# A change to a kernel

A Trainium2 kernel in raw Bass. Each change is traced through the code before it is run; then its result is given, and at the end why.

## The inputs

From the reference program:

~~~python
kernel_name = 'mk_seq_postln_d1_jaxref_r8_ce12b5'
_drawn_inputs = setup_inputs
def setup_inputs(seed: int=0):
    np.random.seed(seed)
    _w = jnp.asarray
    def _L0_attn_setup():
        import jax, jax.numpy as jnp
        import numpy as np
        LN_EPS = 1e-05
        DENOM_EPS = 1e-06
        NUM_HEADS = 16
        def _layer_norm(x, gamma, beta):
            mu = jnp.mean(x, axis=-1, keepdims=True)
            var = jnp.mean(jnp.square(x - mu), axis=-1, keepdims=True)
            return (x - mu) * jax.lax.rsqrt(var + LN_EPS) * gamma + beta
        key = jax.random.key(seed)
        k1, k2, k3 = jax.random.split(key, 3)
        B, L, D = (4, 512, 128)
        x = jax.random.normal(k1, (B, L, D), dtype=jnp.float32)
        gamma = jnp.ones((D,), dtype=jnp.float32)
        beta = jnp.zeros((D,), dtype=jnp.float32)
        Wqkv = jax.random.normal(k2, (D, 3 * D), dtype=jnp.float32) / np.sqrt(D)
        Wout = jax.random.normal(k3, (D, D), dtype=jnp.float32) / np.sqrt(D)
        return {'x': x, 'gamma': gamma, 'beta': beta, 'Wqkv': Wqkv, 'Wout': Wout}
    _L0_attn_in = _L0_attn_setup()
    def _L0_ffn_setup():
        import jax, jax.numpy as jnp
        import numpy as np
        B, S, D, E, F = (2, 256, 128, 14, 256)
        key = jax.random.key(seed)
        k = jax.random.split(key, 4)
        h = jax.random.normal(k[0], (B, S, D), dtype=jnp.float32)
        router_w = jax.random.normal(k[1], (D, E), dtype=jnp.float32) * 0.02
        w1 = jax.random.uniform(k[2], (E, D, F), dtype=jnp.float32, minval=-1.0, maxval=1.0) * float(np.sqrt(6.0 / D))
        w2 = jax.random.uniform(k[3], (E, F, D), dtype=jnp.float32, minval=-1.0, maxval=1.0) * float(np.sqrt(6.0 / F))
        b1 = jnp.zeros((E, F), dtype=jnp.float32)
        b2 = jnp.zeros((E, D), dtype=jnp.float32)
        return {'h': h, 'router_w': router_w, 'w1': w1, 'b1': b1, 'w2': w2, 'b2': b2}
    _L0_ffn_in = _L0_ffn_setup()
    _d = {'L0_attn_x': _L0_attn_in['x'], 'L0_attn_gamma': _L0_attn_in['gamma'], 'L0_attn_beta': _L0_attn_in['beta'], 'L0_attn_Wqkv': _L0_attn_in['Wqkv'], 'L0_attn_Wout': _L0_attn_in['Wout'], 'L0_ffn_router_w': _L0_ffn_in['router_w'], 'L0_ffn_w1': _L0_ffn_in['w1'], 'L0_ffn_b1': _L0_ffn_in['b1'], 'L0_ffn_w2': _L0_ffn_in['w2'], 'L0_ffn_b2': _L0_ffn_in['b2']}
    _x0 = _d['L0_attn_x']
    _d['L0_attn_x'] = jax.random.normal(jax.random.fold_in(jax.random.key(seed), 1), (2, 1024, 128), dtype=_x0.dtype)
    del _x0
    return _d
def setup_inputs(seed=0):
    import zlib
    import numpy as np
    out = dict(_drawn_inputs(seed))
    spreads = {'L0_attn_gamma': (1.0, 0.6),
     'L0_attn_beta': (0.0, 0.1),
     'L0_ffn_b1': (0.0, 0.784),
     'L0_ffn_b2': (0.0, 0.769)}
    factors = {}
    for name, (base, spread) in spreads.items():
        noise = np.random.default_rng([zlib.crc32(name.encode()), seed]).standard_normal(out[name].shape)
        drawn = base * np.exp(spread * noise) if base else spread * noise
        out[name] = jnp.asarray(drawn.astype(out[name].dtype))
    for name, factor in factors.items():
        out[name] = (out[name] * factor).astype(out[name].dtype)
    return out
~~~

## The kernel

This version passes the check below. Parts that the changes do not touch are left out, as marked.

~~~python
from contextlib import ExitStack
import concourse.bass as bass
from concourse import mybir
F32 = mybir.dt.float32
BF16 = mybir.dt.bfloat16
F16 = mybir.dt.float16
I32 = mybir.dt.int32
ALU = mybir.AluOpType
ACT = mybir.ActivationFunctionType
AX = mybir.AxisListType.X
P = 128
D = 128
H, HD = 16, 8
E, F = 14, 256
B, S = 2, 1024
NT = B * S // P
C = 4
NC = NT // C
CB = NC // B
JB = S // P
FC = F // P
ROW = D + 1
# ... lines 23 to 25 left out
U = 4
NP = NT + E - 1
TE = NT + 1
DL = D + E
# ... lines 30 to 38 left out
def build(nc, x, gamma, beta, wqkv, wout, router_w, w1, b1, w2, b2, out):
    with ExitStack() as ctx:
        def sb(name, shape, dt=F32):
            return ctx.enter_context(nc.sbuf_tensor(name, shape, dt))
        def ps(name, shape):
            return ctx.enter_context(nc.psum_tensor(name, shape, F32))
        def sem(name):
            return ctx.enter_context(nc.semaphore(name))
        x1_rows = nc.dram_tensor("x1_rows", [B * S, ROW], F32, kind="Internal").ap()
        out_rows = out.rearrange("b s d -> (b s) d")
        ident = sb("ident", [P, P])
        before = sb("before", [P, P], BF16)
        ones = sb("ones", [P, P], BF16)
# ... lines 52 to 63 left out
        wqkv_sb = sb("wqkv_sb", [P, 3 * D])
        wqkv_g = sb("wqkv_g", [P, 2, D])
        wk_r = sb("wk_r", [P, DL])
        wo_r = sb("wo_r", [P, DL])
        wo_t = sb("wo_t", [P, D])
        rw_sb = sb("rw_sb", [P, E])
        averages = sb("averages", [P, P])
        one_row = sb("one_row", [1, P])
        eps_row = sb("eps_row", [1, C * H])
# ... lines 73 to 81 stand in the diff
        w2_sb = sb("w2_sb", [P, E, FC, D])
        b2_rows = sb("b2_rows", [E, D])
# ... lines 84 to 90 left out
        mv2 = sb("mv2", [P, NT, 2])
        ve = sb("ve", [P, NT])
        ve2 = sb("ve2", [P, NT])
# ... lines 94 to 99 stand in the diff
        xn_t = sb("xn_t", [P, NT, P])
        q_exp = sb("q_exp", [P, NT * P])
        q_pos = sb("q_pos", [P, NT * P])
        q_t = sb("q_t", [P, NT, P])
# ... lines 104 to 109 left out
        ks_h = sb("ks_h", [P, B, H])
        kv_t = sb("kv_t", [P, B, D])
        m_sb = sb("m_sb", [P, B, DL])
        rden = sb("rden", [P, NT, H])
# ... lines 114 to 116 left out
        pre = sb("pre", [P, NT, D])
        rows = sb("rows", [P, NT, ROW])
# ... lines 119 to 140 left out
        step_row = sb("step_row", [1, 32], I32)
# ... lines 142 to 153 left out
        ps_t = ps("ps_t", [P, C, P])
        ps_r = ps("ps_r", [P, C * P])
        ps_q = ps("ps_q", [P, C * P])
        ps_k = ps("ps_k", [P, C, 2 * P])
# ... lines 158 to 165 stand in the diff
        ps_sum = ps_a[:, 0:D + 1]
        ps_at = ps_a[:, 132:132 + D]
# ... lines 168 to 174 stand in the diff
        ps_xt = [ps_t[:, 0, :], ps_r[:, 0:P]]
        ps_h = [ps_q[:, 0:FC * P].rearrange("p (c n) -> p c n", c=FC),
                ps_k[:, 2, 0:FC * P].rearrange("p (c n) -> p c n", c=FC)]
        ps_y = [ps_o[:, 0, 0:D], ps_o[:, 2, 0:D]]
        x_in = [sem(f"x_in{c}") for c in range(NC)]
# ... lines 180 to 195 stand in the diff
        xt_ps, xt_ok = sem("xt_ps"), sem("xt_ok")
        q_ps, k_ps = sem("q_ps"), sem("k_ps")
        q_act, k_act, from_x_ok = sem("q_act"), sem("k_act"), sem("from_x_ok")
# ... lines 199 to 202 left out
        den_ps, rden_ok, wide_ok, rt_ps, qs_ok = sem("den_ps"), sem("rden_ok"), sem("wide_ok"), sem("rt_ps"), sem("qs_ok")
        wo_ps, pre_ok, lg_ok = sem("wo_ps"), sem("pre_ok"), sem("lg_ok")
        x1_ok = sem("x1_ok")
# ... lines 206 to 210 left out
        count_ok, row_ps, steps_ok = sem("count_ok"), sem("row_ps"), sem("steps_ok")
# ... lines 212 to 214 left out
        px_ps, px_ok = sem("px_ps"), sem("px_ok")
        h_ps, hid_ok, y_ps, y_free = sem("h_ps"), sem("hid_ok"), sem("y_ps"), sem("y_free")
        y_ok, st3_ok, mv3_ok = sem("y_ok"), sem("st3_ok"), sem("mv3_ok")
        w1_cur_in = [sem(f"w1_cur_in{k}") for k in range(U)]
# ... lines 219 to 226 stand in the diff
                                                            skip_runtime_bounds_check_because=KNOWN)[1]
        def tile_of(j, e):
# ... lines 229 to 231 left out
        def _(sp):
            def load_x(c):
                b, h = c // CB, c % CB
                src = x[b].rearrange("(p j) d -> p j d", j=JB)[:, C * h:C * h + C, :]
                sp.dma_start(x_sb[:, C * c:C * c + C, :], src).then_inc(x_in[c], 16)
            load_x(0)
            load_x(1)
# ... lines 239 to 245 stand in the diff
            sp.wait_ge(b2k_zero, 1)
            for i in range(3):
                sp.dma_start(b2_k[i:i + 1, :], b2_part[:, i, :]).then_inc(b2k_in, 16)
            def store_x1(c):
                b, h = c // CB, c % CB
                sp.wait_ge(x1_ok, C * c + C)
                sp.wait_ge(weight_ok, c + 1)
                dst = x1_rows.rearrange("(b p j) d -> b p j d", b=B, j=JB)[b][:, C * h:C * h + C, :]
                sp.dma_start(dst, rows[:, C * c:C * c + C, :]).then_inc(x1_out, 16)
            def load_w1(j):
                if j >= U:
                    sp.wait_ge(hid_ok, 2 * (j - U) + 2)
                sp.dma_start(w1_cur[:, j % U, :],
                             w1_sb[:, bass.ds(e[j], 1), :].rearrange("p a n -> p (a n)")).then_inc(w1_cur_in[j % U], 16)
            for c in range(NC):
                store_x1(c)
            sp.wait_ge(w1_in, 16)
            sp.wait_ge(b1_ok, 1)
            sp.wait_ge(steps_ok, 1)
            e = experts(sp)
            for j in range(NP):
                load_w1(j)
# ... lines 268 to 273 stand in the diff
                               pattern=[[-1, P]], channel_multiplier=1).then_inc(pool_c, 1)
            pool.memset(before[:], 1.0).then_inc(pool_c, 1)
# ... lines 276 to 282 stand in the diff
                               pattern=[[-HD, H]], channel_multiplier=1).then_inc(pool_c, 1)
            pool.wait_ge(pool_c, P_HM1)
            pool.affine_select(out=head_mask[:], in_=head_mask[:], compare_op=ALU.is_ge, fill=0.0, base=HD - 1,
                               pattern=[[HD, H]], channel_multiplier=-1).then_inc(pool_c, 1)
            pool.iota(prio_i[:], pattern=[[-1, E]], base=E, channel_multiplier=0).then_inc(pool_c, 1)
            pool.iota(step_i[:], pattern=[[-1, E]], base=0, channel_multiplier=1).then_inc(pool_c, 1)
            pool.iota(slot_i[:], pattern=[[P, NT]], base=0, channel_multiplier=1).then_inc(pool_c, 1)
            pool.iota(col_i[:], pattern=[[1, P]], base=0, channel_multiplier=0).then_inc(pool_c, 1)
            for b in range(B):
                t = pool.iota(token_i[:, b * JB:(b + 1) * JB], pattern=[[1, JB]], base=b * S, channel_multiplier=JB)
# ... lines 293 to 302 stand in the diff
                pool.tensor_tensor(out_, in_, exponent[:, 0:in_.shape[1]], ALU.pow).then_inc(done, 1)
            def rstd_1(c):
                pool.wait_ge(ve_ok, c + 1)
                power(rstd[:, C * c:C * c + C], ve[:, C * c:C * c + C], rstd_ok)
            def rstd_2(c):
                pool.wait_ge(ve2_ok, c + 1)
                power(rstd2[:, C * c:C * c + C], ve2[:, C * c:C * c + C], rstd2_ok)
            def norm1(c):
                pool.wait_ge(x_in[c], 16)
                pool.wait_ge(shift_ok, c + 1)
                for t in range(C * c, C * c + C):
                    pool.tensor_scalar(xn[:, t, 0:D], x_sb[:, t, :], rstd[:, t:t + 1], shift[:, t:t + 1],
                                       ALU.mult, ALU.add).then_inc(xn_ok, 1)
            pool.wait_ge(pool_c, P_EXPONENT)
            rstd_1(0)
            rstd_1(1)
            norm1(1)
            rstd_1(2)
# ... lines 321 to 338 stand in the diff
            stored = 0
            for j in range(NP + 3):
# ... lines 341 to 344 left out
                for t in applied_at(j):
                    stored += 1
                    pool.wait_ge(y_ok, stored)
                    pool.indirect_dma_start(out_rows, bass.IndirectOffsetOnAxis(ap=source[:, t:t + 1], axis=0),
                                            res[:, t, :], None, bounds_check=last_token,
# ... lines 350 to 374 stand in the diff
            def xt(c):
                act.wait_ge(xt_ps, c + 1)
                act.copy(xn_t[:, C * c:C * c + C, :], ps_t[:]).then_inc(xt_ok, 1)
            def q(c):
# ... lines 379 to 385 stand in the diff
                o = slice(C * c, C * c + C)
                act.wait_ge(k_ps, c + 1)
                act.activation(k_exp[:, o, :], ps_k[:, :, 0:D], ACT.Exp).then_inc(k_act, 1)
                act.activation(k_pos[:, o, :], ps_k[:, :, 0:D], ACT.Relu).then_inc(k_act, 1)
            def sums(b):
                act.wait_ge(sum_ps, b + 1)
                act.copy(a_sb[:, b, :], ps_sum).then_inc(sum_ok, 1)
            def sums_t(b):
                act.wait_ge(at_ps, b + 1)
                act.copy(at_sb[:, b, :], ps_at).then_inc(at_ok, 1)
                act.copy(ks_row[:, b, :], ps_ksr).then_inc(at_ok, 1)
            def heads_out(b):
                act.wait_ge(m_ps, b + 1)
                act.copy(m_sb[:, b, :], ps_m).then_inc(m_ok, 1)
            def widen(c):
                o = slice(c * C * P, (c + 1) * C * P)
                act.wait_ge(rden_ok, c + 1)
                act.copy(q_exp[:, o].rearrange("p (a e) -> p a e", e=HD),
                         rden[:, C * c:C * c + C, :].rearrange("p i h -> p (i h)").unsqueeze(2)
                         .to_broadcast([P, C * H, HD])).then_inc(wide_ok, 1)
            def eexp(c):
# ... lines 407 to 442 stand in the diff
            def gelu(j, k):
                act.wait_ge(h_ps, j + 1)
                for c in range(FC):
                    act.activation(hid[:, k, c, :], ps_h[j % 2][:, c, :], ACT.Gelu,
                                   bias=w1_cur[:, k, F + c:F + c + 1]).then_inc(hid_ok, 1)
# ... lines 448 to 456 left out
        def _(dve):
            links = [0]
            def link(ins):
                links[0] += 1
                ins.then_inc(dve_s, 1)
                dve.wait_ge(dve_s, links[0])
# ... lines 463 to 468 left out
            dve.wait_ge(pool_c, P_TOKENS)
# ... lines 470 to 473 left out
            dve.tensor_scalar(far[:], step_i[:], float(NT - 1), float(4 * NT), ALU.is_ge,
                              ALU.mult).then_inc(consts_ok, 1)
# ... lines 476 to 483 stand in the diff
                for t in ts:
                    last = dve.bn_stats(stats[:, t, :], x_sb[:, t, :])
                link(last)
                for t in ts:
                    last = dve.bn_aggr(mv[:, t, :], stats[:, t, :])
                link(last)
                dve.tensor_scalar(ve[:, C * c:C * c + C], mv[:, C * c:C * c + C, 1], LN_EPS, None,
                                  ALU.add).then_inc(ve_ok, 1)
            def shift1(c):
                o = slice(C * c, C * c + C)
                dve.wait_ge(rstd_ok, c + 1)
                dve.scalar_tensor_tensor(out=shift[:, o], in0=mv[:, o, 0], scalar=-1.0, in1=rstd[:, o],
                                         op0=ALU.mult, op1=ALU.mult).then_inc(shift_ok, 1)
                dve.scalar_tensor_tensor(out=std2[:, o], in0=ve[:, o], scalar=2.0, in1=rstd[:, o],
                                         op0=ALU.mult, op1=ALU.mult).then_inc(std2_ok, 1)
            def router_centre():
                dve.wait_ge(mean_ps, 1)
                dve.tensor_tensor(wk_r[:, D:DL], rw_sb[:], ps_mean, ALU.subtract).then_inc(rc_ok, 1)
# ... lines 502 to 517 stand in the diff
                link(dve.tensor_tensor(b2_rest[:, 0, :], b2_rows[:], b2_part[:, 0, :], ALU.subtract))
                link(dve.tensor_copy(b2_part[:, 1, :], b2_rest[:, 0, :]))
                link(dve.tensor_tensor(b2_rest[:, 1, :], b2_rest[:, 0, :], b2_part[:, 1, :], ALU.subtract))
                dve.tensor_copy(b2_part[:, 2, :], b2_rest[:, 1, :]).then_inc(b2_split, 1)
                dve.memset(b2_k[:].bitcast(I32), 0).then_inc(b2k_zero, 1)
            def elu_q(c):
                o = slice(c * C * P, (c + 1) * C * P)
                dve.wait_ge(q_act, 2 * c + 2)
                dve.scalar_tensor_tensor(out=q_t[:, C * c:C * c + C, :].rearrange("p i n -> p (i n)"), in0=q_exp[:, o],
                                         scalar=1.0, in1=q_pos[:, o], op0=ALU.min, op1=ALU.add).then_inc(q_ok, 1)
            def elu_k(c):
                o = slice(C * c, C * c + C)
                dve.wait_ge(k_act, 2 * c + 2)
                dve.scalar_tensor_tensor(out=k_sb[:, o, :], in0=k_exp[:, o, :], scalar=1.0, in1=k_pos[:, o, :],
                                         op0=ALU.min, op1=ALU.add).then_inc(k_ok, 1)
            def logits_x(c):
                o = slice(C * c, C * c + C)
                dve.wait_ge(std2_ok, c + 1)
                dve.tensor_tensor(from_x[:, o, :], ps_k[:, :, D:DL], std2[:, o].unsqueeze(2).to_broadcast([P, C, E]),
                                  ALU.mult).then_inc(from_x_ok, 1)
            def key_sums(b):
                dve.wait_ge(sum_ok, b + 1)
                dve.tensor_scalar(ks_h[:, b, :], head_mask[:], a_sb[:, b, D:D + 1], None, ALU.mult).then_inc(ks_ok, 1)
            def own_heads(b):
                dve.wait_ge(kvt_ps, b + 1)
                dve.tensor_tensor(kv_t[:, b, :], ps_kvt, blocks[:].rearrange("p h e -> p (h e)"),
# ... lines 544 to 555 stand in the diff
                dve.tensor_tensor(lg[:, o, :], ps_o[:, :, D:DL], from_x[:, o, :], ALU.add).then_inc(lg_ok, 1)
                dve.scalar_tensor_tensor(out=pre[:, o, :], in0=x_sb[:, o, :], scalar=2.0, in1=ps_o[:, :, 0:D],
                                         op0=ALU.mult, op1=ALU.add).then_inc(pre_ok, 1)
            def stats2_(c):
                ts = range(C * c, C * c + C)
                dve.wait_ge(pre_ok, c + 1)
                for t in ts:
                    last = dve.bn_stats(stats2[:, t, :], pre[:, t, :])
                link(last)
                for t in ts:
                    last = dve.bn_aggr(mv2[:, t, :], stats2[:, t, :])
                link(last)
                dve.tensor_scalar(ve2[:, C * c:C * c + C], mv2[:, C * c:C * c + C, 1], LN_EPS, None,
                                  ALU.add).then_inc(ve2_ok, 1)
            def route(c):
                o = slice(C * c, C * c + C)
                prio_b = prio[:].unsqueeze(1).to_broadcast([P, C, E])
                top_b = top[:, o].unsqueeze(2).to_broadcast([P, C, E])
                dve.wait_ge(lg_ok, c + 1)
                link(dve.tensor_reduce(top[:, o], lg[:, o, :], AX, ALU.max))
                link(dve.tensor_tensor(is_top[:], lg[:, o, :], top_b, ALU.is_equal))
                link(dve.tensor_tensor(ranked[:], is_top[:], prio_b, ALU.mult))
                link(dve.tensor_reduce(first[:, o], ranked[:], AX, ALU.max))
                first_b = first[:, o].unsqueeze(2).to_broadcast([P, C, E])
                dve.tensor_tensor(lower[:, o, :], first_b, prio_b, ALU.is_gt).then_inc(lower_ok, 1)
                dve.tensor_tensor(chosen[:, o, :], prio_b, first_b, ALU.is_equal).then_inc(chosen_ok, 1)
                link(dve.tensor_tensor(below[:, o, :], lg[:, o, :], top_b, ALU.subtract))
# ... lines 583 to 588 stand in the diff
                o = slice(C * c, C * c + C)
                dve.wait_ge(eexp_ok, c + 1)
                link(dve.tensor_reduce(e_sum[:, o], e_exp[:, o, :], AX, ALU.add))
                dve.reciprocal(rows[:, o, D], e_sum[:, o]).then_inc(weight_ok, 1)
            def place():
                dve.wait_ge(rk_ps, NC)
                link(dve.tensor_tensor(place_m[:], ps_rank[:, 0:NT, :], chosen[:], ALU.mult))
                with nc.allow_low_precision(reason="places are whole numbers below 2**24"):
                    link(dve.tensor_reduce(place_i[:], place_m[:], AX, ALU.add))
# ... lines 598 to 612 left out
            def sources():
                dve.wait_ge(src_ps, 1)
                dve.tensor_copy(source[:], ps_src).then_inc(source_ok, 1)
            def owned():
                link(dve.tensor_tensor(after_b[:, :, 0:E], begin_i[:].unsqueeze(1).to_broadcast([P, NT, E]),
                                       slot_no[:].unsqueeze(2).to_broadcast([P, NT, E]), ALU.is_le))
                link(dve.tensor_tensor(owner[:], after_b[:, :, 0:E], after_b[:, :, 1:E + 1], ALU.subtract))
# ... lines 620 to 622 left out
            for t in range(C):
                dve.tensor_scalar(xn[:, t, 0:D], x_sb[:, t, :], mv[:, t, 0:1], rstd[:, t:t + 1],
                                  ALU.subtract, ALU.mult).then_inc(xn_ok, 1)
            shift1(0)
# ... lines 627 to 691 stand in the diff
            def weighted(t):
                dve.wait_ge(acc_in[t], 16)
                dve.tensor_scalar(share[:, t, :], owner[:, t, :], acc[:, t, D:D + 1], None,
                                  ALU.mult).then_inc(share_ok, 1)
            def add(j):
# ... lines 697 to 701 left out
                dve.scalar_tensor_tensor(out=tile, in0=ps_y[j % 2],
                                         scalar=share[:].rearrange("p t e -> p (t e)")[:, bass.ds(tile_of(j, e) * E + e[j], 1)],
                                         in1=tile, op0=ALU.mult, op1=ALU.add).then_inc(y_free, 1)
# ... lines 705 to 728 left out
        def _(pe):
            def mm(o, l, r, start=True, stop=True):
                return pe.matmul(o, l, r, start=start, stop=stop)
            def tr_x(c):
                pe.wait_ge(xn_ok, C * c + C)
                if c:
                    pe.wait_ge(xt_ok, c)
                for i in range(C):
                    last = pe.transpose(ps_t[:, i, :], xn[:, C * c + i, 0:D], ident[:])
                last.then_inc(xt_ps, 1)
# ... lines 739 to 749 left out
            def weights_bias():
                beta_col = vec_cols[:, E * FC + 1:E * FC + 2]
                pe.wait_ge(vec_ok, 1)
                pe.wait_ge(wqkv_in, 16)
                mm(ps_bkv, beta_col.to_broadcast([P, P]), wqkv_sb[:, D:3 * D]).then_inc(bias_ps, 1)
                mm(ps_bq, wqkv_sb[:, 0:D], beta_col).then_inc(bias_ps, 1)
            def proj_q(c):
                pe.wait_ge(xt_ok, c + 1)
                pe.wait_ge(wg_ok, 2)
                if c:
                    pe.wait_ge(q_act, 2 * c)
                mm(ps_q[:], wqkv_g[:, 0, :], xn_t[:, C * c:C * c + C, :].rearrange("p i n -> p (i n)")).then_inc(q_ps, 1)
            def proj_k(c):
                pe.wait_ge(xt_ok, c + 1)
                if c:
                    pe.wait_ge(from_x_ok, c)
                    pe.wait_ge(k_act, 2 * c)
# ... lines 767 to 776 stand in the diff
            def sum_k(c):
                if c == 0:
                    pe.wait_ge(x_ones, 1)
                elif c == CB:
                    pe.wait_ge(m_ok, 1)
                pe.wait_ge(k_ok, c + 1)
                for t in range(C * c, C * c + C):
                    last = mm(ps_sum, k_sb[:, t, :], xn[:, t, :], t % JB == 0, t % JB == JB - 1)
                if c % CB == CB - 1:
                    last.then_inc(sum_ps, 1)
            def turn_sums(b):
                pe.wait_ge(sum_ok, b + 1)
                pe.transpose(ps_at, a_sb[:, b, 0:D], ident[:])
                pe.transpose(ps_ksr, a_sb[:, b, D:D + 1], ident[:]).then_inc(at_ps, 1)
# ... lines 791 to 797 stand in the diff
                pe.wait_ge(kvt_ok, b + 1)
                pe.wait_ge(wor_ok, 1)
                mm(ps_m, kv_t[:, b, :], wo_r[:]).then_inc(m_ps, 1)
# ... lines 801 to 819 stand in the diff
                pe.wait_ge(m_ok, c // CB + 1)
# ... lines 821 to 823 left out
                for i in range(C):
                    last = mm(ps_o[:, i, 0:DL], qs_t[:, C * c + i, :], m_sb[:, c // CB, :])
                last.then_inc(wo_ps, 1)
            def ranks(c):
                pe.wait_ge(lower_ok, c + 1)
                pe.wait_ge(chosen_ok, c + 1)
                if c == 0:
                    pe.wait_ge(k_act, 2 * NC)
                    pe.wait_ge(from_x_ok, NC)
                for t in range(C * c, C * c + C):
                    mm(ps_rank, ones[:], lower[:, t:t + 1, :].to_broadcast([P, TE, E]), t == 0, False)
                    if t + 1 < NT:
                        mm(ps_rank[:, t + 1:NT, :], ones[:], chosen[:, t:t + 1, :].to_broadcast([P, NT - 1 - t, E]),
                           False, False)
                mm(ps_rank[:, C * c:C * c + C, :], before[:], chosen[:, C * c:C * c + C, :],
                   False, c == NC - 1).then_inc(rk_ps, 1)
            def invert():
                pe.wait_ge(ids_ok, 1)
                pe.wait_ge(m_ok, B)
                for t in range(NT):
# ... lines 844 to 898 stand in the diff
                if t >= 2:
                    pe.wait_ge(px_ok, t - 1)
                pe.transpose(ps_xt[t % 2], acc[:, t, 0:D], ident[:]).then_inc(px_ps, 1)
            def hidden(j):
                pe.wait_ge(px_ok, min(j, NT - 1) + 1)
                pe.wait_ge(w1_cur_in[j % U], 16 * (j // U) + 16)
                tile = xs_t[:, bass.ds(tile_of(j, e), 1), :].rearrange("p a n -> p (a n)")
                for c in range(FC):
                    last = mm(ps_h[j % 2][:, c, :], w1_cur[:, j % U, c * P:(c + 1) * P], tile)
                last.then_inc(h_ps, 1)
            def output(j):
# ... lines 910 to 912 left out
                for c in range(FC):
                    mm(ps_y[j % 2], hid[:, j % U, c, :], w2_sb[:, bass.ds(e[j], 1), c, :].rearrange("p a n -> p (a n)"),
                       c == 0, False)
                mm(ps_y[j % 2], ones[:], b2_k[:, bass.ds(e[j] * D, D)], False, True).then_inc(y_ps, 1)
            pe.wait_ge(steps_ok, 1)
# ... lines 918 to 924 stand in the diff
                if j + 1 < NP:
# ... lines 926 to 944 left out
~~~

## The check

Each version is built for the chip and then run in the instruction-level simulator with its race detector on. The run must end, and the outputs must be finite and agree with the reference within bounds. A version can fail by a data race, a semaphore race, a deadlock, NaN or inf, wrong values, a read of memory that it has not written, or a refusal by the build. The simulator fills memory that was never written with NaN and refuses most reads of bytes that still belong to an earlier tile. The race detector takes semaphore waits and drains, with what follows from them, as order. Queue order serves between TensorE's matmuls and transposes, except in the row-tile case below; on another engine it does not order a compute instruction's write after an earlier compute instruction's read, whatever the distance. It also counts as data races, when nothing orders them, two engines on one PSUM bank and 32-partition quadrant, reads included; two matmuls from different row tiles of one tiling mode into one bank and quadrant; and two Pool instructions in which different Q7 cores both read or both write the same 16 partitions, the cores being counted from each operand's start partition. A wait on an engine's compute instruction covers its earlier compute instructions. Most reads of SBUF or PSUM bytes last written under another tensor's name are refused, padding included.

## Change 1, to the kernel above

~~~diff
--- before.py
+++ after.py
@@ -73,9 +73,8 @@
         blocks = sb("blocks", [P, H, HD])
         bq = sb("bq", [P, 1])
         bv = sb("bv", [1, D])
-        bk_rest = sb("bk_rest", [P, 2, D])
-        bk_part = sb("bk_part", [P, 2, D], BF16)
-        bk_k = sb("bk_k", [P, DL], BF16)
+        bk_row = sb("bk_row", [1, 2, DL])
+        nothing = sb("nothing", [P, 240], BF16)
         vec_rows = sb("vec_rows", [E * FC + 2, P])
         vec_cols = sb("vec_cols", [P, E * FC + 2])
         w1_sb = sb("w1_sb", [P, E, WB])
@@ -94,6 +93,7 @@
         rstd = sb("rstd", [P, NT])
         shift = sb("shift", [P, NT])
         rstd2 = sb("rstd2", [P, NT])
+        shift2 = sb("shift2", [P, NT])
         exponent = sb("exponent", [P, C])
         std2 = sb("std2", [P, NT])
         xn = sb("xn", [P, NT, D + 1])
@@ -158,8 +158,8 @@
         ps_a = ps("ps_a", [P, 512])
         ps_o = ps("ps_o", [P, C, 2 * P])
         ps_vec = ps_a[:, 0:E * FC + 2]
-        ps_mean = ps_o[:, 0, 0:E]
-        ps_wot = ps_o[:, 2, 0:D]
+        ps_mean = ps_k[:, 0, 0:E]
+        ps_wot = ps_o[:, 1, 0:D]
         ps_wor = ps_o[:, 0, 0:E]
         ps_bkv = ps_r[:, 0:2 * D]
         ps_bq = ps_r[:, 2 * D:2 * D + 1]
@@ -168,7 +168,8 @@
         ps_ksr = ps_a[0:1, 260:260 + D]
         ps_kvt = ps_a[:, 0:D]
         ps_m = ps_a[:, 132:132 + DL]
-        ps_den = ps_r[:, 0:C * H]
+        def r_of(c):
+            return ps_q if c == 2 else ps_r
         ps_rank = ps_k[:, 0:2, :].rearrange("p i n -> p (i n)")[:, 0:TE * E].rearrange("p (t e) -> p t e", e=E)
         ps_src = ps_a[:, 0:NT]
         ps_row = ps_t[0:1, 1, 0:32]
@@ -180,16 +181,16 @@
         vec_in, wqkv_in, wout_in, rw_in = sem("vec_in"), sem("wqkv_in"), sem("wout_in"), sem("rw_in")
         w1_in, w2_in, b2_in, b2k_in = sem("w1_in"), sem("w2_in"), sem("b2_in"), sem("b2k_in")
         pool_c = sem("pool_c")
-        x_ones = sem("x_ones")
+        x_ones, filler_ok = sem("x_ones"), sem("filler_ok")
         mean_ps, rc_ok = sem("mean_ps"), sem("rc_ok")
         wot_ps, wot_ok, wor_ps, wor_ok = sem("wot_ps"), sem("wot_ok"), sem("wor_ps"), sem("wor_ok")
-        wg_ok, bias_ps, bias_ok, bk_ok, bk_zero = sem("wg_ok"), sem("bias_ps"), sem("bias_ok"), sem("bk_ok"), sem("bk_zero")
+        wg_ok, bias_ps, bias_ok, bk_zero = sem("wg_ok"), sem("bias_ps"), sem("bias_ok"), sem("bk_zero")
         vec_ps, vec_ok, b1_ok = sem("vec_ps"), sem("vec_ok"), sem("b1_ok")
         consts_ok = sem("consts_ok")
         b2_split, b2k_zero = sem("b2_split"), sem("b2k_zero")
         dve_s = sem("dve_s")
         ve_ok, rstd_ok = sem("ve_ok"), sem("rstd_ok")
-        ve2_ok, rstd2_ok = sem("ve2_ok"), sem("rstd2_ok")
+        ve2_ok, rstd2_ok, shift2_ok = sem("ve2_ok"), sem("rstd2_ok"), sem("shift2_ok")
         ve3_ok, rstd3_ok = sem("ve3_ok"), sem("rstd3_ok")
         shift_ok, std2_ok = sem("shift_ok"), sem("std2_ok")
         xn_ok = sem("xn_ok")
@@ -219,8 +220,8 @@
         out_in = sem("out_in")
         block = ctx.enter_context(nc.Block())
         N_CONSTS = 7
-        (P_IDENT0, P_IDENT, P_BEF0, P_BEFORE, P_ONES, P_HM0, P_HM1, P_HEAD, P_PRIO, P_STEP, P_SLOT, P_COL,
-         P_TOKENS, P_EXPONENT, P_AVERAGES, P_ONE_ROW, P_EPS_ROW, P_BLOCKS) = range(1, 19)
+        (P_IDENT0, P_IDENT, P_BEF0, P_BEFORE, P_ONE_ROW, P_HM0, P_HM1, P_HEAD, P_PRIO, P_STEP, P_SLOT, P_COL,
+         P_TOKENS, P_EXPONENT, P_AVERAGES, P_EPS_ROW, P_BLOCKS) = range(1, 18)
         def experts(engine):
             return nc.values_load_multi_w_load_instructions(step_row[0:1, 0:NP], engines=[engine.engine],
                                                             min_val=0, max_val=E - 1,
@@ -239,7 +240,6 @@
             load_x(2)
             load_x(3)
             sp.dma_start(wo_r[:, 0:D], wout).then_inc(wout_in, 16)
-            sp.dma_start(rw_sb[:], router_w).then_inc(rw_in, 16)
             sp.dma_start(w1_sb[:, :, 0:F], w1.rearrange("e d f -> d e f")).then_inc(w1_in, 16)
             sp.dma_start(w2_sb[:], w2.rearrange("e (c f) d -> f e c d", f=P)).then_inc(w2_in, 16)
             sp.wait_ge(b2_split, 1)
@@ -268,6 +268,8 @@
             sp.wait_ge(out_in, 16 * NT)
         @block.gpsimd
         def _(pool):
+            pool.memset(ones[:], 1.0).then_inc(filler_ok, 1)
+            pool.memset(nothing[:], 0.0).then_inc(filler_ok, 1)
             pool.memset(ident[:], 0.0).then_inc(pool_c, 1)
             pool.wait_ge(pool_c, P_IDENT0)
             pool.affine_select(out=ident[:], in_=ident[:], compare_op=ALU.not_equal, fill=1.0, base=0,
@@ -276,7 +278,7 @@
             pool.wait_ge(pool_c, P_BEF0)
             pool.affine_select(out=before[:], in_=before[:], compare_op=ALU.is_gt, fill=0.0, base=0,
                                pattern=[[1, P]], channel_multiplier=-1).then_inc(pool_c, 1)
-            pool.memset(ones[:], 1.0).then_inc(pool_c, 1)
+            pool.memset(one_row[:], 1.0).then_inc(pool_c, 1)
             pool.memset(head_mask[:], 1.0).then_inc(pool_c, 1)
             pool.wait_ge(pool_c, P_HM0)
             pool.affine_select(out=head_mask[:], in_=head_mask[:], compare_op=ALU.is_ge, fill=0.0, base=0,
@@ -293,10 +295,9 @@
             t.then_inc(pool_c, 1)
             pool.memset(exponent[:], -0.5).then_inc(pool_c, 1)
             pool.memset(averages[:], 1.0 / D).then_inc(pool_c, 1)
-            pool.memset(one_row[:], 1.0).then_inc(pool_c, 1)
             pool.memset(eps_row[:], DENOM_EPS).then_inc(pool_c, 1)
             pool.memset(xn[:, :, D:D + 1], 1.0).then_inc(x_ones, 1)
-            pool.memset(bk_k[:].bitcast(I32), 0).then_inc(bk_zero, 1)
+            pool.memset(bk_row[:], 0.0).then_inc(bk_zero, 1)
             pool.wait_ge(pool_c, P_HEAD)
             pool.tensor_copy(blocks[:], head_mask[:].unsqueeze(2).to_broadcast([P, H, HD])).then_inc(pool_c, 1)
             def power(out_, in_, done):
@@ -321,18 +322,14 @@
             norm1(2)
             rstd_1(3)
             norm1(3)
-            def norm2(c):
-                pool.wait_ge(rstd2_ok, c + 1)
-                for t in range(C * c, C * c + C):
-                    pool.tensor_scalar(rows[:, t, 0:D], pre[:, t, :], mv2[:, t, 0:1], rstd2[:, t:t + 1],
-                                       ALU.subtract, ALU.mult).then_inc(x1_ok, 1)
             for c in range(NC):
                 rstd_2(c)
-                norm2(c)
             last_token = pool.to_reg(B * S - 1)
             pool.wait_ge(x1_out, 16 * NC)
             pool.wait_ge(source_ok, 1)
             for t in range(NT):
+                if t >= 4:
+                    pool.wait_ge(px_ok, t - 3)
                 pool.indirect_dma_start(acc[:, t, :], None, x1_rows,
                                         bass.IndirectOffsetOnAxis(ap=source[:, t:t + 1], axis=0),
                                         bounds_check=last_token, oob_is_err=False).then_inc(acc_in[t], 16)
@@ -350,25 +347,30 @@
                                             oob_is_err=False).then_inc(out_in, 16)
         @block.scalar
         def _(act):
-            act.dma_start(vec_rows[0:E * FC, :], b1.rearrange("e (c f) -> (e c) f", c=FC)).then_inc(vec_in, 16)
+            act.dma_start(wqkv_sb[:], wqkv).then_inc(wqkv_in, 16)
             act.dma_start(vec_rows[E * FC:E * FC + 1, :], gamma.rearrange("(a d) -> a d", a=1)).then_inc(vec_in, 16)
             act.dma_start(vec_rows[E * FC + 1:E * FC + 2, :], beta.rearrange("(a d) -> a d", a=1)).then_inc(vec_in, 16)
-            act.dma_start(wqkv_sb[:], wqkv).then_inc(wqkv_in, 16)
+            act.dma_start(vec_rows[0:E * FC, :], b1.rearrange("e (c f) -> (e c) f", c=FC)).then_inc(vec_in, 16)
+            act.dma_start(rw_sb[:], router_w).then_inc(rw_in, 16)
             act.dma_start(b2_rows[:], b2).then_inc(b2_in, 16)
             def scale_weights():
+                act.wait_ge(vec_ps, 1)
+                act.copy(vec_cols[:], ps_vec).then_inc(vec_ok, 1)
                 act.wait_ge(vec_ok, 1)
                 act.wait_ge(wqkv_in, 16)
                 gamma_col = vec_cols[:, E * FC:E * FC + 1]
                 act.mul(wk_r[:, 0:D], wqkv_sb[:, D:2 * D], gamma_col).then_inc(wg_ok, 1)
                 act.mul(wqkv_g[:, 0, :], wqkv_sb[:, 0:D], gamma_col).then_inc(wg_ok, 1)
+            def biases():
+                act.wait_ge(bias_ps, 2)
+                act.wait_ge(bk_zero, 1)
+                for i in range(2):
+                    act.copy(bk_row[:, i, 0:D], ps_bkv[0:1, 0:D]).then_inc(bias_ok, 1)
+                act.copy(bq[:], ps_bq).then_inc(bias_ok, 1)
+                act.copy(bv[:], ps_bkv[0:1, D:2 * D]).then_inc(bias_ok, 1)
             def scale_v():
                 act.mul(wqkv_g[:, 1, :], wqkv_sb[:, 2 * D:3 * D],
                         vec_cols[:, E * FC:E * FC + 1]).then_inc(wg_ok, 1)
-            def biases():
-                act.wait_ge(bias_ps, 2)
-                act.wait_ge(bk_ok, 3)
-                act.copy(bq[:], ps_bq).then_inc(bias_ok, 1)
-                act.copy(bv[:], ps_bkv[0:1, D:2 * D]).then_inc(bias_ok, 1)
             def router_weights():
                 act.wait_ge(wot_ps, 1)
                 act.copy(wo_t[:], ps_wot).then_inc(wot_ok, 1)
@@ -379,7 +381,7 @@
                 o = slice(c * C * P, (c + 1) * C * P)
                 act.wait_ge(q_ps, c + 1)
                 if c == 0:
-                    act.wait_ge(bias_ok, 2)
+                    act.wait_ge(bias_ok, 4)
                 act.activation(q_exp[:, o], ps_q[:], ACT.Exp, bias=bq[:]).then_inc(q_act, 1)
                 act.activation(q_pos[:, o], ps_q[:], ACT.Relu, bias=bq[:]).then_inc(q_act, 1)
             def k(c):
@@ -407,36 +409,45 @@
                 act.wait_ge(below_ok, c + 1)
                 act.activation(e_exp[:, C * c:C * c + C, :], scaled[:, C * c:C * c + C, :], ACT.Exp).then_inc(eexp_ok, 1)
             act.preload_act_table(ACT.Exp)
+            def x1(c):
+                act.wait_ge(shift2_ok, c + 1)
+                for t in range(C * c, C * c + C):
+                    act.activation(rows[:, t, 0:D], pre[:, t, :], ACT.Identity, bias=shift2[:, t:t + 1],
+                                   scale=rstd2[:, t:t + 1]).then_inc(x1_ok, 1)
             scale_weights()
+            biases()
             xt(0)
             scale_v()
-            biases()
             xt(1)
             k(0)
+            router_weights()
             q(0)
-            router_weights()
             xt(2)
             k(1)
             q(1)
             xt(3)
+            sums(0)
             k(2)
-            sums(0)
             sums_t(0)
+            q(2)
             heads_out(0)
-            q(2)
+            k(3)
             widen(0)
-            k(3)
             q(3)
             widen(1)
             sums(1)
             sums_t(1)
             heads_out(1)
             widen(2)
+            widen(3)
             eexp(0)
-            widen(3)
+            x1(0)
             eexp(1)
+            x1(1)
             eexp(2)
+            x1(2)
             eexp(3)
+            x1(3)
             def tile_t(t):
                 act.wait_ge(px_ps, t + 1)
                 act.copy(xs_t[:, t, :], ps_xt[t % 2]).then_inc(px_ok, 1)
@@ -476,8 +487,6 @@
             dve.memset(after_b[:, :, E:E + 1], 0.0).then_inc(consts_ok, 1)
             dve.wait_ge(consts_ok, N_CONSTS - 1)
             dve.tensor_tensor(step_e[:], far[:], step_i[:], ALU.add).then_inc(consts_ok, 1)
-            dve.wait_ge(vec_ps, 1)
-            dve.tensor_copy(vec_cols[:], ps_vec).then_inc(vec_ok, 1)
             def stats1(c):
                 dve.wait_ge(x_in[c], 16)
                 ts = range(C * c, C * c + C)
@@ -502,16 +511,6 @@
             def router_out():
                 dve.wait_ge(wor_ps, 1)
                 dve.tensor_copy(wo_r[:, D:DL], ps_wor).then_inc(wor_ok, 1)
-            def key_bias():
-                dve.wait_ge(bias_ps, 2)
-                dve.wait_ge(bk_zero, 1)
-                link(dve.tensor_copy(bk_part[:, 0, :], ps_bkv[:, 0:D]))
-                dve.tensor_copy(bk_k[0:1, 0:D], bk_part[0:1, 0, :]).then_inc(bk_ok, 1)
-                link(dve.tensor_tensor(bk_rest[:, 0, :], ps_bkv[:, 0:D], bk_part[:, 0, :], ALU.subtract))
-                link(dve.tensor_copy(bk_part[:, 1, :], bk_rest[:, 0, :]))
-                dve.tensor_copy(bk_k[32:33, 0:D], bk_part[32:33, 1, :]).then_inc(bk_ok, 1)
-                link(dve.tensor_tensor(bk_rest[:, 1, :], bk_rest[:, 0, :], bk_part[:, 1, :], ALU.subtract))
-                dve.tensor_copy(bk_k[64:65, 0:D], bk_rest[64:65, 1, :]).then_inc(bk_ok, 1)
             def split_b2():
                 dve.wait_ge(b2_in, 16)
                 link(dve.tensor_copy(b2_part[:, 0, :], b2_rows[:]))
@@ -544,12 +543,13 @@
                                   ALU.mult).then_inc(kvt_ok, 1)
             def denominators(c):
                 dve.wait_ge(den_ps, c + 1)
-                dve.reciprocal(rden[:, C * c:C * c + C, :].rearrange("p i h -> p (i h)"), ps_den).then_inc(rden_ok, 1)
+                dve.reciprocal(rden[:, C * c:C * c + C, :].rearrange("p i h -> p (i h)"),
+                               r_of(c)[:, 0:C * H]).then_inc(rden_ok, 1)
             def divide(c):
                 o = slice(C * c, C * c + C)
                 dve.wait_ge(rt_ps, c + 1)
                 dve.tensor_tensor(qs_t[:, o, :].rearrange("p i n -> p (i n)"), q_t[:, o, :].rearrange("p i n -> p (i n)"),
-                                  ps_r[:], ALU.mult).then_inc(qs_ok, 1)
+                                  r_of(c)[:], ALU.mult).then_inc(qs_ok, 1)
             def attended(c):
                 o = slice(C * c, C * c + C)
                 dve.wait_ge(wo_ps, c + 1)
@@ -583,6 +583,8 @@
             def soften(c):
                 o = slice(C * c, C * c + C)
                 dve.wait_ge(rstd2_ok, c + 1)
+                dve.scalar_tensor_tensor(out=shift2[:, o], in0=mv2[:, o, 0], scalar=-1.0, in1=rstd2[:, o],
+                                         op0=ALU.mult, op1=ALU.mult).then_inc(shift2_ok, 1)
                 dve.tensor_tensor(scaled[:, o, :], below[:, o, :], rstd2[:, o].unsqueeze(2).to_broadcast([P, C, E]),
                                   ALU.mult).then_inc(below_ok, 1)
             def weigh(c):
@@ -627,65 +629,64 @@
             shift1(1)
             router_centre()
             stats1(2)
-            key_bias()
             shift1(2)
             stats1(3)
+            split_b2()
+            elu_k(0)
             shift1(3)
-            elu_k(0)
             logits_x(0)
             elu_q(0)
-            split_b2()
+            router_out()
             elu_k(1)
             logits_x(1)
-            router_out()
+            key_sums(0)
             elu_q(1)
-            key_sums(0)
             elu_k(2)
             logits_x(2)
             dve.wait_ge(pool_c, P_BLOCKS)
             own_heads(0)
             denominators(0)
             elu_q(2)
-            divide(0)
-            denominators(1)
             elu_k(3)
             logits_x(3)
+            divide(0)
+            elu_q(3)
+            denominators(1)
+            attended(0)
             divide(1)
-            attended(0)
-            elu_q(3)
+            key_sums(1)
+            own_heads(1)
             stats2_(0)
+            denominators(2)
+            denominators(3)
             attended(1)
-            key_sums(1)
             route(0)
-            own_heads(1)
+            divide(2)
+            divide(3)
             stats2_(1)
+            route(1)
             soften(0)
-            denominators(2)
-            route(1)
-            divide(2)
-            denominators(3)
-            weigh(0)
-            soften(1)
-            divide(3)
             attended(2)
-            stats2_(2)
             attended(3)
             route(2)
             route(3)
-            soften(2)
+            soften(1)
+            stats2_(2)
             stats2_(3)
-            weigh(1)
             place()
             steps()
+            weigh(0)
+            soften(2)
+            weigh(1)
+            soften(3)
+            sources()
             weigh(2)
-            soften(3)
+            weigh(3)
+            dve.wait_ge(row_ps, 1)
+            dve.tensor_copy(step_row[:], ps_row).then_inc(steps_ok, 1)
             dve.wait_ge(w1_in, 16)
             dve.tensor_copy(w1_sb[:, :, F:WB],
                             vec_cols[:, 0:E * FC].rearrange("p (e c) -> p e c", c=FC)).then_inc(b1_ok, 1)
-            sources()
-            weigh(3)
-            dve.wait_ge(row_ps, 1)
-            dve.tensor_copy(step_row[:], ps_row).then_inc(steps_ok, 1)
             owned()
             dve.wait_ge(steps_ok, 1)
             e = experts(dve)
@@ -767,10 +768,10 @@
                 else:
                     pe.wait_ge(wg_ok, 1)
                     pe.wait_ge(rc_ok, 1)
-                    pe.wait_ge(bk_ok, 3)
-                    pe.wait_ge(pool_c, P_ONES)
+                    pe.wait_ge(bias_ok, 2)
+                    pe.wait_ge(pool_c, P_ONE_ROW)
                 for b in range(2):
-                    mm(ps_k[:, 2 * b:2 * b + 2, 0:DL], ones[0:96, :], bk_k[0:96, :].unsqueeze(1).to_broadcast([96, 2, DL]), True, False)
+                    mm(ps_k[:, 2 * b:2 * b + 2, 0:DL], one_row[:], bk_row[:], True, False)
                     for i in range(2):
                         last = mm(ps_k[:, 2 * b + i, 0:DL], xn_t[:, C * c + 2 * b + i, :], wk_r[:], False, i == 1)
                 last.then_inc(k_ps, 1)
@@ -791,7 +792,7 @@
             def keys_values(b):
                 pe.wait_ge(at_ok, 2 * b + 2)
                 pe.wait_ge(wg_ok, 3)
-                pe.wait_ge(bias_ok, 2)
+                pe.wait_ge(bias_ok, 4)
                 mm(ps_kvt, wqkv_g[:, 1, :], at_sb[:, b, :], True, False)
                 mm(ps_kvt, bv[:], ks_row[:, b, :], False, True).then_inc(kvt_ps, 1)
             def values_out(b):
@@ -801,19 +802,22 @@
             def den(c):
                 pe.wait_ge(ks_ok, c // CB + 1)
                 pe.wait_ge(q_ok, c + 1)
-                if c:
-                    pe.wait_ge(qs_ok, c)
+                if c == 0:
+                    pe.wait_ge(pool_c, P_EPS_ROW)
+                    pe.wait_ge(bias_ok, 4)
+                elif c == 2:
+                    pe.wait_ge(q_act, 2 * NC)
                 else:
-                    pe.wait_ge(pool_c, P_EPS_ROW)
-                    pe.wait_ge(bias_ok, 2)
-                mm(ps_den, one_row[:], eps_row[:], True, False)
+                    pe.wait_ge(qs_ok, 1 if c == 1 else 2)
+                den_c = r_of(c)[:, 0:C * H]
+                mm(den_c, one_row[:], eps_row[:], True, False)
                 for i in range(C):
-                    last = mm(ps_den[:, H * i:H * i + H], q_t[:, C * c + i, :], ks_h[:, c // CB, :], False, i == C - 1)
+                    last = mm(den_c[:, H * i:H * i + H], q_t[:, C * c + i, :], ks_h[:, c // CB, :], False, i == C - 1)
                 last.then_inc(den_ps, 1)
             def turn_den(c):
                 pe.wait_ge(wide_ok, c + 1)
                 for i in range(C):
-                    last = pe.transpose(ps_r[:, i * P:i * P + P], q_exp[:, (C * c + i) * P:(C * c + i + 1) * P], ident[:])
+                    last = pe.transpose(r_of(c)[:, i * P:i * P + P], q_exp[:, (C * c + i) * P:(C * c + i + 1) * P], ident[:])
                 last.then_inc(rt_ps, 1)
             def attend(c):
                 pe.wait_ge(qs_ok, c + 1)
@@ -844,55 +848,79 @@
                     pe.wait_ge(spot_ok, t + 1)
                     last = mm(ps_src, at_spot[:, t, :], ids[:, t, :], t == 0, t == NT - 1)
                 last.then_inc(src_ps, 1)
+            def keep_busy(bank, n):
+                for i in range(n):
+                    mm(bank, ones[:], nothing[:])
+            idle_o = ps_o[:, 2, 0:240]
+            idle_t = ps_t[:, 0:2, :].rearrange("p i n -> p (i n)")[:, 0:240]
+            pe.wait_ge(filler_ok, 2)
+            keep_busy(idle_o, 16)
             pe.wait_ge(pool_c, P_IDENT)
             pe.wait_ge(vec_in, 48)
             pe.transpose(ps_vec, vec_rows[:], ident[0:E * FC + 2, 0:E * FC + 2]).then_inc(vec_ps, 1)
+            keep_busy(idle_o, 6)
+            weights_bias()
             weights_mean()
+            keep_busy(idle_o, 6)
+            tr_x(0)
             weights_turn()
-            weights_bias()
-            tr_x(0)
+            keep_busy(idle_o, 4)
             tr_x(1)
             proj_k(0)
             proj_q(0)
             tr_x(2)
             weights_router()
+            keep_busy(idle_o, 4)
             proj_k(1)
             sum_k(0)
             proj_q(1)
             tr_x(3)
+            keep_busy(idle_o, 4)
+            proj_k(2)
             sum_k(1)
-            proj_k(2)
+            proj_q(2)
+            keep_busy(idle_o, 2)
             turn_sums(0)
+            keep_busy(idle_o, 4)
             keys_values(0)
+            den(0)
             values_out(0)
-            den(0)
-            proj_q(2)
+            proj_k(3)
+            pe.wait_ge(xt_ok, NC)
+            keep_busy(idle_t, 2)
+            turn_den(0)
+            proj_q(3)
             sum_k(2)
-            turn_den(0)
-            proj_k(3)
             attend(0)
             den(1)
-            proj_q(3)
+            sum_k(3)
+            keep_busy(idle_t, 6)
             turn_den(1)
-            sum_k(3)
+            turn_sums(1)
             attend(1)
-            turn_sums(1)
             keys_values(1)
+            den(2)
             values_out(1)
-            den(2)
+            keep_busy(idle_t, 4)
+            den(3)
+            keep_busy(idle_t, 8)
             turn_den(2)
             pe.wait_ge(consts_ok, N_CONSTS)
             ranks(0)
-            den(3)
+            turn_den(3)
+            keep_busy(idle_t, 6)
             attend(2)
             ranks(1)
-            turn_den(3)
+            keep_busy(idle_t, 6)
             attend(3)
+            keep_busy(idle_t, 14)
             ranks(2)
+            keep_busy(idle_t, 4)
             ranks(3)
+            keep_busy(idle_t, 14)
             invert()
+            keep_busy(idle_t, 4)
             pe.wait_ge(count_ok, 1)
-            pe.wait_ge(xt_ok, NC)
             mm(ps_row, count[:], ident[:, 0:32]).then_inc(row_ps, 1)
             def turn(t):
                 pe.wait_ge(acc_in[t], 16)
@@ -918,7 +946,9 @@
             e = experts(pe)
             pe.wait_ge(w2_in, 16)
             pe.wait_ge(b2k_in, 48)
+            keep_busy(idle_o, 24)
             turn(0)
+            keep_busy(idle_o, 6)
             turn(1)
             hidden(0)
             for j in range(NP):
~~~

### Trace

1. Hunks in order.
- Buffers: `bk_rest`, `bk_part`, `bk_k` go; `bk_row` [1,2,142], `nothing` [P,240] bf16 and `shift2` [P,16] arrive.
- PSUM: `ps_mean` moves to `ps_k[:,0]`, `ps_wot` to `ps_o[:,1]`; `r_of(c)` picks `ps_q` for c=2.
- Semaphores: `filler_ok`, `shift2_ok` added, `bk_ok` removed; the `P_` list becomes `range(1, 18)`.
- DMAs: `rw_sb` moves to the ACT queue, whose order changes.
- Pool: `ones` and `nothing` first, `one_row` fifth, `bk_row` memset, `norm2` removed, gathers throttled on `px_ok`.
- ACT: copies `vec_cols`, makes `bk_row`, runs `x1(c)`, reordered.
- DVE: loses `vec_cols` and `key_bias`, gains `shift2`, reordered.
- PE: K=1 key bias, new `den` waits, `keep_busy` into `ps_o[:,2]` and `ps_t[:,0:2]`, reordered.

2. Space. Per partition, 1024+512+284 = 1820 bytes leave; 1136+480+64 = 1680 arrive. SBUF use shrinks and PSUM allocation is unchanged.

3. Pool numbering. Increments: ident 1,2; before 3,4; one_row 5; head_mask 6,7,8; iotas 9,10,11,12; tokens 13; exponent 14; averages 15; eps_row 16; blocks 17. The tuple holds 17 names in that order. `ones` counts on `filler_ok`, and PE starts with `pe.wait_ge(filler_ok, 2)`, which covers both filler operands for every later use. No printed line uses `P_ONES`.

4. `vec_cols` now comes from ACT. `act.wait_ge(vec_ok, 1)` follows its copy, so its own scalar read is ordered. PE's `weights_bias` waits `vec_ok`. Does the late DVE copy into `w1_sb[:, :, F:WB]` still see it, having no `vec_ok` wait? DVE has by then waited `k_act` in `elu_k`, an ACT increment later than the copy; a wait covers earlier ACT instructions. Ordered.

5. Key bias. ACT waits `bias_ps` 2 and `bk_zero` 1, then writes both halves of `bk_row` (`bias_ok` 1,2), `bq` (3), `bv` (4). `proj_k(0)` waits `bias_ok` 2 and `P_ONE_ROW`; the zero columns 128..141 are covered through ACT's `bk_zero` wait. The product is [1,128] against [1,2,142], giving [128,2,142] inside one `ps_k` bank. The start matmul covers both slices and the following ones add. The numbers are the fp32 bias itself in place of its three bf16 parts. `q(0)`, `keys_values` and `den(0)` wait 4, matching four increments.

6. Moved PSUM views. `ps_mean` shares bank 0 of `ps_k`; the next PE write there is `proj_k(0)`, after `rc_ok` 1 from DVE's read. `ps_wot` and `ps_wor` now share the first bank of `ps_o`. Could PE write `ps_wor` while ACT reads `ps_wot`? `weights_router` is left out, but its operand `wo_t` is the result of that very read, and `wot_ok` is the semaphore for it; the order rests on that data wait, which the diff leaves alone. `attend(0)` needs `m_ok`, and `values_out` waits `wor_ok`, so DVE's read of `ps_wor` is finished.

7. Filler. `ps_o[:,2]` lies in the second `ps_o` bank (byte 2048 on). Until `attend(0)` nobody reads it, and the last early `idle_o` filler is before `keys_values(0)`. The late 24 and 6 come after `steps_ok`, which DVE raises after `attended(3)`. `idle_t` begins after `pe.wait_ge(xt_ok, NC)`, when ACT has read all of `ps_t`; it ends before `mm(ps_row, ...)`. Nothing is open for accumulation in either bank: `ps_rank` is in `ps_k`, the sums in `ps_a`. Clearing `has_written` reaches only the written bank, as the Trainium skill's PSUM page states. No collision.

8. `r_of`. c=0: `ps_r`, after `bias_ok` 4 (ACT's reads done). c=1: `qs_ok` 1, `divide(0)` done. c=2: `ps_q`, after `q_act` 8, the last ACT read of it. c=3: `ps_r`, `qs_ok` 2, `divide(1)` done. `turn_den(c)` follows `wide_ok`, itself after `rden_ok`, so DVE's denominators read is over. Widening overwrites `q_exp` after `elu_q(c)`: `rden_ok` is raised later on DVE in all four cases. `ps_h[0]` reuses `ps_q` only after `steps_ok`, beyond `divide(2)`.

9. Deadlock, start. PE: vec, bias (needs ACT's vec copy), mean, `tr_x(0)` (DVE's first four `xn`), turn. DVE's `router_centre` needs `mean_ps`, which depends on no DVE work. ACT `biases()` before `xt(0)` needs `bias_ps` 2 and `bk_zero` 1 only. `tr_x(2)` needs `shift_ok` 3, given after `stats1(2)`. `shift1(3)` after `elu_k(0)` needs `k_act` 2, from `proj_k(0)`. `tr_x(3)` needs `xt_ok` 3, and ACT reaches `xt(2)` after `q(0)`.

10. Deadlock, middle. PE reaches `sum_k(1)` with ACT at `sums(0)`; `k(2)` follows, its `k_ps` 3 already given. `own_heads(0)` needs `keys_values(0)`, which needs `at_ok` 2 after `k(2)`. `proj_k(3)` needs `from_x_ok` 3, before `own_heads(0)`. `sum_k(2)` needs `m_ok` 1: ACT's `heads_out(0)` is before `k(3)`. `attend(0)` needs `divide(0)`, which follows `elu_k(3)` (`k_act` 8). `denominators(1)` sits behind `elu_q(3)`, whose `q_ps` 4 comes before `den(1)` on PE. No cycle.

11. Deadlock, end of attention. DVE takes denominators 2 and 3 together; PE issues `den(2)`, `values_out(1)`, `den(3)` before `turn_den(2)`. `values_out(1)` needs `own_heads(1)`, earlier on DVE. `ranks(0)` needs `route(0)`, before `divide(2)`. `ranks(1)` needs `route(1)`, behind `divide(3)`, whose `turn_den(3)` is before it. `attended(3)` needs `attend(3)`; only waits already met by `attended(2)` can stand in it (three lines left out). `weigh(0)` needs `eexp(0)`, given by `soften(0)`; `eexp(3)` needs `x1(2)`, whose `shift2_ok` 3 comes in `soften(2)`.

12. `x1`. `scale*pre + shift2` with `shift2 = -mean*rstd2` equals the old `(pre-mean)*rstd2`. ACT waits `shift2_ok` c+1; DVE raised it after `rstd2_ok`, so Pool's `rstd2` is covered transitively. The bias and scale are [P,1] fp32. `rows[:, :, D]` is still DVE's, and `store_x1` waits both `x1_ok` and `weight_ok`. `x1_ok` totals 16, as before.

13. Gather throttle. t=4 waits `px_ok` 1, t=10 waits 7, t=15 waits 12. `turn(t)` needs `acc_in[t]`, so gather t depends on tile t-4 only. Does anything before tile 11 need Pool's later loop? Pool's `applied_at` work concerns finished tiles, and its definition is left out; tile t can be touched up to step t+13, so the first application comes well past the step that turns tile 11. Where DVE calls `weighted(t)` is left out too; an up-front run over all 16 would matter, but no printed line shows one.

14. Late `b1_ok`. SP waits `w1_in`, `b1_ok`, `steps_ok`; `w1_cur` is loaded after all three. DVE's copy has only a DMA wait of its own, `w1_in`, and stands behind DVE's wait for `row_ps`.

15. Weighing. No printed line shows a fault. The riskiest new access is the filler into `ps_t` and `ps_o`, closed by `pe.wait_ge(xt_ok, NC)` and `pe.wait_ge(steps_ok, 1)`. The remaining doubt is the `px_ok` throttle against unseen loop lines. The forecast is a pass.

Verdict before the run: it passes the check (chance of passing: 80 in 100).

### Result

The version passed the check. It also gave the right result on a Trainium2 chip.

## Why change 1 passed

A near version failed with a data race:

~~~text
PsumBankConflict: PSUM bank conflict (core 0): DVE READ(ps_o) and the earlier PE WRITE(ps_o) both use PSUM bank 6, partitions 0-31, and nothing orders them: the earlier instruction is PE instruction #37 and engine DVE is only synchronized with PE instructions through #26.
Prior Instruction I-1918 :  PE Matmult wait:S[wout_in]>=16 out=[dt.float32@ps_o_set+256:[[1024, 128], [1, 128]]] in=[dt.float32@ident_set:[[128, 128], [1, 128]], dt.float32@wo_r_set:[[142, 128], [1, 128]]] start_tensor_calc=True stop_tensor_calc=True is_transpose=True tile_size=(128, 128) tile_position=(0, 0)  update:S[wot_ps]++1
[cut]
~~~

From that version to this one:

~~~diff
--- before.py
+++ after.py
@@ -159,5 +159,5 @@
         ps_o = ps("ps_o", [P, C, 2 * P])
         ps_vec = ps_a[:, 0:E * FC + 2]
-        ps_mean = ps_o[:, 0, 0:E]
+        ps_mean = ps_k[:, 0, 0:E]
         ps_wot = ps_o[:, 1, 0:D]
         ps_wor = ps_o[:, 0, 0:E]
~~~

`ps_wot` had to leave `ps_o[:, 2, ...]`: PE now issues `keep_busy(idle_o, 4)` into that bank right after `weights_turn()`, with no printed wait between that and ACT's `act.copy(wo_t[:], ps_wot)`. Its new place, `ps_o[:, 1, 0:D]`, shares a 2 KiB bank with `ps_o[:, 0, ...]`, since each slice is 256 fp32, or 1 KiB.

The line that keeps this right is `ps_mean = ps_k[:, 0, 0:E]`. DVE's read in `router_centre` then uses the first `ps_k` bank. PE's next write there is `proj_k(0)`, behind `pe.wait_ge(rc_ok, 1)`.

The near version left `ps_mean` at `ps_o[:, 0, 0:E]`. Its message names PE #37, writing `ps_o_set+256` and raising `wot_ps`: the `ps_wot` transpose, whose printed wait is `S[wout_in]>=16`. The message does not name the DVE read, but it is synchronized only through #26, and the other printed DVE reads of `ps_o`, in `router_out`, `attended` and `add`, wait for later PE work; that leaves `router_centre`, whose `ps_mean` is the one view that the repair moves. In the kernel before the change, `ps_mean` and `ps_wot` sat in different banks of `ps_o`.

The deciding rule is bank plus 32-partition quadrant, not address. The stated check, the message and the Trainium skill's PSUM page agree on it.

The trace in hindsight. The forecast was right. Step 6 decided it: it puts `ps_mean` in `ps_k` and closes its reuse with `rc_ok` 1. It never pairs the moved `ps_wot` write with the DVE read, the pair that failed in the near version, but the separate bank it records closes that. Step 6 on `ps_wot` against `ps_wor` rested on the left-out `weights_router`, step 9 on the left-out `weights_mean`, step 11 on three left-out lines of `attend`, and step 13 on a guess about `applied_at` and the calls of `weighted`. The pass settles, for the simulated run, the doubt over the `px_ok` throttle. Step 15 named the filler as the riskiest access; the near run points to the PSUM views that moved to make room for it.

To carry over. When a change moves a PSUM view to free a bank for filler matmuls, list every view now in its new 2 KiB bank and find a wait between each engine's read there and the next PE write, even at disjoint columns.
